# A change to a kernel

A Trainium2 kernel in raw Bass. Each change is traced through the code before it is run; then its result is given, and at the end why.

## The inputs

From the reference program:

~~~python
kernel_name = 'mk_audio_tower_d1_tok_aud1d768_r4_1e7425'
~~~

The reference program's inputs, by name, type and shape:

~~~text
x: float32 [32, 40000]
L0_tok_mel_filters: float32 [40, 51]
L0_tok_dct: float32 [13, 40]
L0_tok_w_proj: float32 [13, 192]
L0_tok_b_proj: float32 [192]
L0_attn_norm1_w: float32 [192]
L0_attn_norm2_w: float32 [192]
L0_attn_wq: float32 [192, 512]
L0_attn_wk: float32 [192, 512]
L0_attn_wv: float32 [192, 192]
L0_attn_wo: float32 [192, 192]
L0_attn_bo: float32 [192]
L0_attn_u_param: float32 [8, 64]
L0_attn_v_param: float32 [8, 64]
L0_attn_w_pos: float32 [8, 64, 32]
L0_attn_w1: float32 [192, 384]
L0_attn_b1: float32 [384]
L0_attn_w2: float32 [384, 192]
L0_attn_b2: float32 [192]
L0_ffn_gate_weight: float32 [16, 192]
L0_ffn_Wg: float32 [16, 768, 192]
L0_ffn_Wu: float32 [16, 768, 192]
L0_ffn_Wd: float32 [16, 192, 768]
L0_ffn_Ws_g: float32 [384, 192]
L0_ffn_Ws_u: float32 [384, 192]
L0_ffn_Ws_d: float32 [192, 384]
~~~

## The kernel

This version passes the check below. Parts that the changes do not touch are left out, as marked.

~~~python
import math
from contextlib import ExitStack
import numpy as np
import concourse.bass as bass
from concourse import mybir
F32 = mybir.dt.float32
F32R = mybir.dt.float32r
ALU = mybir.AluOpType
ACT = mybir.ActivationFunctionType
AX_X = mybir.AxisListType.X
BATCH, AUDIO = 32, 40000
FRAME_LEN, FRAME_STEP = 100, 160
FRAMES = 1 + (AUDIO - FRAME_LEN) // FRAME_STEP
BINS = FRAME_LEN // 2 + 1
MELS, MFCC, D = 40, 13, 192
HEADS, DK = 8, 64
DV = D // HEADS
N_POS = 32
# ... lines 19 to 23 left out
F_EXP = 4 * D
F_SH = F_EXP // 2
TP = 125
NT = FRAMES // TP
KD = 96
NK = D // KD
PAIRS = HEADS // 2
RANGE = 125
ND = 2 * RANGE + 1
NDE = ND + 1
PITCH = 2 * FRAMES - 1
SLOTS = HEADS
VC = 32
QUAD = 128 // VC
ZROWS, ZTIMES = 80, 5
SCALE = 1.0 / math.sqrt(DK)
# ... lines 40 to 45 stand in the diff
    n = np.arange(FRAME_LEN, dtype=np.float64)
    window = 0.54 - 0.46 * np.cos(2.0 * np.pi * n / (FRAME_LEN - 1))
    angle = 2.0 * np.pi * np.outer(n, np.arange(BINS)) / FRAME_LEN
    return (np.concatenate([np.cos(angle), np.sin(angle)], 1) * window[:, None]).astype(np.float32)
def basis_table():
    half = N_POS // 2
    rate = np.exp(np.log(np.float32((FRAMES + 1) / 2.0)) / np.float32(half)).astype(np.float32)
# ... lines 53 to 57 left out
PARTS = ((0, 0, 0), (1, 0, 0), (0, 1, 0), (2, 0, 1), (2, 1, 1))
# ... lines 59 to 65 left out
def sprayed(eng, dst, src, done):
    for rows in SPRAY:
        eng.dma_start(dst[rows], src[rows]).then_inc(done, 16)
def tower(nc, w, hx_d, bias_d, h1_d, xs_d, xnT_d, scT_d, sem, n_batch=BATCH):
    ctx = ExitStack()
    def sb(name, shape, dt=F32):
        return ctx.enter_context(nc.sbuf_tensor("sb_" + name, shape, dt))
    def pb(name, shape):
        return ctx.enter_context(nc.psum_tensor("ps_" + name, shape, F32))
    with ctx:
# ... lines 76 to 85 stand in the diff
        n1w = sb("n1w", [128, 2])
        n2w = sb("n2w", [128, 2])
# ... lines 88 to 94 stand in the diff
        bz = sb("bz", [128, 2, NDE], F32R)
        bb = sb("bb", [TP, NT, 2 * D])
        tiny = sb("tiny", [MELS, 1])
        power = sb("power", [TP, 2 * NT])
# ... lines 99 to 106 stand in the diff
        t_inv = sb("t_inv", [TP, NT])
        t_v = sb("t_v", [TP, 2 * NT])
        t_y = sb("t_y", [TP, 2 * NT])
# ... lines 110 to 116 stand in the diff
        rsb = sb("rsb", [TP, 2, NT, ND])
        bsk = sb("bsk", [TP, 4, NT, FRAMES])
        ssb = sb("ssb", [TP, 2, NT, FRAMES])
        prob = sb("prob", [TP, 2, NT, FRAMES])
        mx = sb("mx", [TP, 2, NT])
        rs = sb("rs", [TP, NT, HEADS])
        rinv = sb("rinv", [TP, NT, HEADS])
# ... lines 124 to 149 left out
        qps = [pb(f"qps{i}", [128, 512]) for i in range(2)]
        tps = pb("tps", [128, 512])
        cps = pb("cps", [128, 512])
        w_ld = sem("w_ld")
# ... lines 154 to 160 stand in the diff
        c_hi = sem("c_hi")
        fr_ld = sem("fr_ld")
        t_mm = sem("t_mm")
        t_ev = sem("t_ev")
        t_ch = sem("t_ch")
        hx_st = sem("hx_st")
        q_mm = sem("q_mm")
        q_ev = [sem(f"q_ev{i}") for i in range(2)]
# ... lines 169 to 190 left out
        d_mm = sem("d_mm")
        d_ev = sem("d_ev")
# ... lines 193 to 206 stand in the diff
            if not isinstance(value, int) or value > 0:
                eng.wait_ge(s, value)
        def q_freed(eng, b, use):
            wait(eng, q_ev[use % 2], 2 * (Q_USES // 2 * b + use // 2))
        def q_count(b, use):
# ... lines 212 to 217 stand in the diff
                return [(i - j) if 0 <= i - j <= last else None for j in range(5)]
            head = min(5, n_batch + 4)
# ... lines 220 to 226 left out
        def bank2(ps, n, rows):
            return ps[0:rows, 0:2 * n].rearrange("p (t n) -> p t n", t=2)
        block = ctx.enter_context(nc.Block())
        @block.sync
# ... lines 231 to 238 stand in the diff
                (n1w[:], w["n1w"]), (n2w[:], w["n2w"]), (b1[:], w["b1"]),
                (ucol[:], w["u"]), (vcol[:], w["v"]),
# ... lines 241 to 255 left out
            sp.wait_ge(z_set, 3)
# ... lines 257 to 259 left out
            for r in range(0, HEADS * FRAMES // ZROWS, ZTIMES):
                sp.dma_start(flat[:, r:r + ZTIMES], zeros[0:ZROWS].rearrange("p (a n) -> p a n", a=1).to_broadcast([ZROWS, ZTIMES, PITCH])).then_inc(zero_st, 16)
            def body(bt, bq, bb_, bc, bd):
# ... lines 263 to 269 stand in the diff
                    br, pair = biases(s, bq, bb_)
                    if br is not None:
                        for h in (2 * pair, 2 * pair + 1):
                            q_evacuated(sp, br, R_USE[h])
                            wait(sp, bsk_ld[h % 4], 32 * (2 * (br - 1) + h // 4 + 1))
                            if isinstance(br, int) and br == 0 and h == 0:
                                sp.wait_ge(zero_st, 16 * (HEADS * FRAMES // ZROWS // ZTIMES))
# ... lines 277 to 292 left out
            def load_bias(b, h):
                wait(sp, r_st[h % 2], 32 * (4 * b + h // 2 + 1))
                wait(sp, s_add, 2 * (HEADS * b + h - 4) + 2)
                base = bias_d[h, 0:1, FRAMES - 1:FRAMES]
                for rows in SPRAY:
                    src = bass.AP(base.tensor, base.offset + (PITCH - 1) * rows.start, [[PITCH - 1, rows.stop - rows.start], [(PITCH - 1) * TP, NT], [1, FRAMES]])
                    sp.dma_start(bsk[rows, h % 4], src).then_inc(bsk_ld[h % 4], 16)
# ... lines 300 to 303 left out
        def _(pool):
            g = nc.gpsimd
# ... lines 306 to 312 stand in the diff
            pool.wait_ge(w_ld, W_LOADS)
            pool.wait_ge(z_set, 7)
            def vz_copy(b, i):
                apart(pool, READY, (q_ev[0], q_count(b, V_USE[0])), (q_ev[1], q_count(b, V_USE[1])),
                      (pv_mm, HEADS * (b - 1) + 4 * i + 4))
                g.tensor_copy(vz[:, :, QUAD * i:QUAD * i + QUAD, 0:DV], vtmp[:, :, i * KD:(i + 1) * KD].rearrange("p t (h n) -> p t h n", h=4)).then_inc(vz_in, 1)
            def body(bt, bq, bb_, bc, bd):
                for s in range(SLOTS):
                    if bc is not None and s == 0:
                        apart(pool, READY, (r_inv, bc + 1), (inv_mm, bc))
                        g.tensor_copy(rinv_w[:].rearrange("p t h n -> p (t h) n"),
                                      rinv[:].rearrange("p t (h n) -> p (t h) n", n=1).to_broadcast([TP, NT * HEADS, VC])).then_inc(r_wide, 1)
                    if bb_ is not None and s == 1:
                        vz_copy(bb_, 1)
                    if bc is not None and s == 1:
                        pool.wait_ge(hxl_ld, 32 * (bc + 1))
                        g.tensor_tensor(hxl[:], hxl[:], bb[:], ALU.add).then_inc(c_hb, 1)
                    if bc is not None and s == 3:
                        pool.wait_ge(c_ch, C_CHAIN * bc + 3)
                        g.tensor_tensor(c_y[:], c_v[:], power[:, 0:NT], ALU.pow).then_inc(c_ch, 1)
                        g.tensor_tensor(xb[:], x1[:], hxl[:, :, 0:D], ALU.add).then_inc(c_xb, 1)
# ... lines 334 to 340 left out
                    if bd is not None and s == 6:
                        pool.wait_ge(d_ev, D_USES * bd + 3)
# ... lines 343 to 349 left out
        def _(act):
            a = nc.scalar
            a.preload_act_table_set(EXP_SET)
# ... lines 353 to 359 stand in the diff
                        p = QK_SLOT[s - 1]
                        act.wait_ge(q_mm, Q_USES * bq + QK_USE[p] + 1)
                        ps = bank2(qps[QK_USE[p] % 2], FRAMES, 128)
                        wait(act, s_mm, HEADS * (bq - 1) + 2 * p + 2)
                        a.activation(qu[:, p], ps[:, 0], ACT.Identity, bias=ucol[:, p:p + 1]).then_inc(q_ev[QK_USE[p] % 2], 1)
                        a.activation(kk[:, p], ps[:, 1], ACT.Copy).then_inc(q_ev[QK_USE[p] % 2], 1)
                    br, pair = biases(s, bq, bb_)
                    if br is not None:
                        for h in (2 * pair, 2 * pair + 1):
                            act.wait_ge(q_mm, Q_USES * br + R_USE[h] + 1)
                            wait(act, r_st[h % 2], 32 * (4 * br + h // 2))
                            a.activation(rsb[:, h % 2], bank2(qps[R_USE[h] % 2], NDE, TP)[:, :, 0:ND], ACT.Copy).then_inc(q_ev[R_USE[h] % 2], 2)
                    if bb_ is not None and s < HEADS:
                        n = HEADS * bb_ + s
                        for t in range(NT):
# ... lines 375 to 379 left out
                            a.activation(prob[:, s % 2, t], ssb[:, s % 2, t], ACT.Exp, bias=mx[:, s % 2, t:t + 1],
                                         scale=-1.0, accum_out=rs[:, t, s:s + 1]).then_inc(p_exp, 1)
                    if bc is not None and s == 0:
                        act.wait_ge(inv_mm, bc + 1)
                        wait(act, ot_ev, bc)
# ... lines 385 to 391 stand in the diff
                        act.wait_ge(c_ev, C_USES * bc + 1)
                        a.activation(junk[:], x1[:, 0], ACT.Square, accum_out=ss[:, 0:1]).then_inc(c_ch, 1)
                        act.wait_ge(c_ch, b0 + 1)
                        a.activation(junk[:], x1[:, 1], ACT.Square, accum_out=ss[:, 1:2]).then_inc(c_ch, 1)
                    if bd is not None and s == 1:
                        act.wait_ge(d_mm, D_USES * bd + 2)
                        a.activation(sige[:], cps[0:TP, 0:NT * EXPERTS].rearrange("p (t n) -> p t n", t=NT), ACT.Exp, scale=-1.0).then_inc(d_ev, 1)
                    if bc is not None and s == 4:
                        act.wait_ge(c_mm, C_USES * bc + 2)
                        ps = bank2(cps, FRAMES, 128)
                        for k in range(2):
                            a.activation(h2sp[:, 0, k], ps[:, k], ACT.Copy, scale=n2w[:, k:k + 1]).then_inc(c_hi, 1)
                    if bc is not None and s == 5:
                        act.wait_ge(c_mm, C_USES * bc + 3)
                        ps = bank2(cps, FRAMES, 128)
                        a.activation(gT[:, 0], ps[:, 0], ACT.Gelu, bias=b1[:, 0:1])
                        a.activation(gT[:, 1], ps[:, 1], ACT.Gelu, bias=b1[:, 1:2]).then_inc(c_ev, 1)
# ... lines 409 to 419 stand in the diff
                        act.wait_ge(c_mm, C_USES * bc + 4)
                        a.activation(gT[:, 2], bank2(cps, FRAMES, 128)[:, 0], ACT.Gelu, bias=b1[:, 2:3]).then_inc(c_ev, 1)
                        a.preload_act_table_set(EXP_SET)
                    if bq is not None and s == 3:
                        for t in range(NT):
                            act.wait_ge(q_mm, Q_USES * bq + V_USE[t] + 1)
                            if t == 0:
# ... lines 427 to 433 stand in the diff
                        for k in range(2):
                            a.activation(hsp[:, 0, k], ps[:, k], ACT.Copy, scale=n1w[:, k:k + 1]).then_inc(t_hi, 1)
            rounds(act, body)
        @block.vector
        def _(dve):
# ... lines 439 to 451 stand in the diff
                    dve.wait_ge(pt_mm, n + 1)
                    wait(dve, pv_mm, n - 1)
                    v.tensor_copy(ptsb[:, h % 2], ptps[:]).then_inc(pt_ev, 1)
            def body(bt, bq, bb_, bc, bd):
                for s in range(SLOTS):
                    if bc is not None and s == 0:
                        dve.wait_ge(p_exp, 2 * HEADS * (bc + 1))
# ... lines 459 to 468 left out
                    if s == 0:
                        pt_copy(bc, HEADS - 1)
                    if s > 0:
                        pt_copy(bb_, s - 1)
                    if bc is not None and s == 1:
                        dve.wait_ge(pv_mm, HEADS * (bc + 1))
# ... lines 475 to 488 stand in the diff
                        v.tensor_tensor(x1[:], bank2(cps, D, TP), hxl[:, :, D:2 * D], ALU.add).then_inc(c_ev, 1)
                    if bc is not None and s == 4:
                        ps = bank2(cps, FRAMES, 128)
                        dve.wait_ge(c_hi, 2 * (bc + 1))
                        for k in range(2):
                            ins = v.scalar_tensor_tensor(out=h2sp[:, 1, k], in0=ps[:, k], scalar=n2w[:, k:k + 1], in1=h2sp[:, 0, k].bitcast(F32),
                                                         op0=ALU.mult, op1=ALU.subtract)
                        ins.then_inc(c_ev, 1)
                    if bd is not None and s == 0:
                        dve.wait_ge(d_mm, D_USES * bd + 1)
                        wait(dve, c_st, 80 * bd)
                        v.tensor_copy(xnT[:], bank2(cps, FRAMES, KD)).then_inc(d_ev, 1)
                    if bc is not None and s == 3:
                        dve.wait_ge(c_ch, C_CHAIN * bc + 2)
                        v.tensor_scalar(c_v[:], ss[:], 1.0 / D, EPS, ALU.mult, ALU.add).then_inc(c_ch, 1)
# ... lines 504 to 507 left out
                    if bd is not None and s == 1:
                        dve.wait_ge(d_ev, D_USES * bd + 2)
                        v.tensor_scalar(sige[:], sige[:], 1.0, None, ALU.add).then_inc(c_sg, 1)
                        dve.wait_ge(c_sg, 2 * bd + 1)
                        v.reciprocal(xs[:, :, 256:SROW], sige[:]).then_inc(c_sg, 1)
                    if bd is not None and s == 6:
                        dve.wait_ge(d_mm, D_USES * bd + 3)
                        wait(dve, scT_st, 16 * bd)
                        v.tensor_copy(scT[:], tps[0:EXPERTS, 0:FRAMES]).then_inc(d_ev, 1)
                    if bc is not None and s == 7:
                        b0 = D_CHAIN * bc
                        wait(dve, c_st, 80 * bc)
                        dve.wait_ge(d_ch, b0 + 6)
                        for t in range(NT):
# ... lines 522 to 528 stand in the diff
                        for t in range(NT):
                            v.bn_aggr(t_mv[:, t], t_stats[:, t]).then_inc(t_ch, 1)
                        dve.wait_ge(t_ch, b0 + 4)
                        v.tensor_scalar(t_v[:, 0:NT], t_mv[:, :, 1], EPS, None, ALU.add).then_inc(t_ch, 1)
# ... lines 533 to 537 left out
                        v.tensor_scalar(t_v[:, NT:2 * NT], t_inv[:], EPS, None, ALU.add).then_inc(t_ch, 1)
                    if bt is not None and s == 6:
# ... lines 540 to 542 left out
                        for t in range(NT):
                            v.tensor_scalar(hx[:, t, D:2 * D], hx[:, t, 0:D], t_mv[:, t, 0:1], t_y[:, t:t + 1], ALU.subtract, ALU.mult).then_inc(t_ch, 1)
# ... lines 545 to 548 left out
                    if bc is not None and s == 6:
                        b0 = D_CHAIN * bc
                        dve.wait_ge(c_mm, C_USES * bc + 5)
                        dve.wait_ge(c_xb, bc + 1)
                        wait(dve, c_st, 80 * bc)
                        v.tensor_tensor(h1[:], bank2(cps, D, TP), xb[:], ALU.add).then_inc(c_ev, 1)
                        dve.wait_ge(c_ev, C_USES * bc + 5)
# ... lines 556 to 561 left out
                        v.tensor_scalar(d_v[:], c_mv[:, :, 1], EPS, None, ALU.add).then_inc(d_ch, 1)
                    if bt is not None and s == 7:
                        ps = bank2(tps, FRAMES, 128)
                        dve.wait_ge(t_hi, 2 * (bt + 1))
                        for k in range(2):
                            ins = v.scalar_tensor_tensor(out=hsp[:, 1, k], in0=ps[:, k], scalar=n1w[:, k:k + 1], in1=hsp[:, 0, k].bitcast(F32),
                                                         op0=ALU.mult, op1=ALU.subtract)
                        ins.then_inc(t_ev, 1)
            rounds(dve, body)
        @block.tensor
# ... lines 572 to 582 stand in the diff
                for k in range(NK):
                    for t in range(NT):
                        ins = nc.tensor.transpose(ps[:, k, t * TP:(t + 1) * TP], src[:, t, k * rows:(k + 1) * rows], ident[0:TP, 0:TP])
                ins.then_inc(s, 1)
            def natural(ps, lhsT, rhs, s):
# ... lines 588 to 592 left out
            def pair_scores(b, p):
                q_evacuated(pe, b, QK_USE[p])
                wait(pe, s_add, 2 * (HEADS * b + 2 * p))
                for t in range(NT):
                    for i in range(2):
                        rows = slice(64 * i, 64 * i + 64)
# ... lines 599 to 610 left out
            def row_inverses(bt, bq, b, bd):
                if b is not None:
                    pe.wait_ge(r_wide, b + 1)
                    if bq is not None:
                        pe.wait_ge(t_ev, T_USES * (bq + 1))
                    elif bd is not None:
                        wait(pe, d_ev, D_USES * bd)
                    wait(pe, inv_ev, b)
# ... lines 619 to 625 stand in the diff
                    h = 2 * p
                    if h % QUAD == 0:
                        pe.wait_ge(vz_in, 2 * b + 1 + h // QUAD)
                    if h == 0:
                        wait(pe, ot_ev, b)
                    pe.wait_ge(pt_ev, HEADS * b + h + 2)
# ... lines 632 to 637 left out
            def body(bt, bq, bb_, bc, bd):
                for s in range(SLOTS):
                    if bb_ is not None and s % 2 == 0:
                        pair_scores(bb_, s // 2)
                    br, pair = biases(s, bq, bb_)
                    if br is not None:
# ... lines 644 to 653 stand in the diff
                    if s > 0:
                        probs_T(bb_, s - 1)
                    if bd is not None and s == 0:
                        pe.wait_ge(d_ch, D_CHAIN * bd + D_CHAIN)
                        pe.wait_ge(c_ev, C_USES * bd + 5)
                        transposes(bank2(cps, FRAMES, KD), xs[:, :, 0:D], d_mm)
                    if bd is not None and s == 1:
                        pe.wait_ge(d_ev, D_USES * bd + 1)
                        natural(cps[0:TP, 0:NT * EXPERTS].rearrange("p (t n) -> p t n", t=NT), xnT, gate, d_mm)
                    if bc is not None and s == 2:
                        if bd is not None:
                            pe.wait_ge(d_ev, D_USES * bd + 2)
                        pe.wait_ge(ot_ev, bc + 1)
                        natural(bank2(cps, D, TP), otsb, wo, c_mm)
                    if bc is not None and s == 4:
                        pe.wait_ge(c_ch, C_CHAIN * bc + C_CHAIN)
                        pe.wait_ge(c_ev, C_USES * bc + 1)
                        transposes(bank2(cps, FRAMES, 128), h2n, c_mm)
# ... lines 672 to 678 stand in the diff
                    if bc is not None and s == 5:
                        pe.wait_ge(c_ev, C_USES * bc + 2)
                        ps = bank2(cps, FRAMES, 128)
                        for j in range(2):
                            col = COLS["w1"][0] + j * 128
                            for k, (wk, xp, xk) in enumerate(PARTS):
                                ins = m(ps[:, j], wsp[:, wk, col:col + 128], h2sp[:, xp, xk], start=k == 0, stop=k == len(PARTS) - 1)
                        ins.then_inc(c_mm, 1)
                    if bc is not None and s == 6:
                        pe.wait_ge(c_ev, C_USES * bc + 4)
                        natural(bank2(cps, D, TP), gT, w2, c_mm)
                    if bt is not None and s in T_SLOT:
                        apart(pe, READY, (t_ev, T_USES * bt + T_SLOT[s]))
                        if T_SLOT[s] == 0:
                            if bc is not None:
                                pe.wait_ge(inv_ev, bc + 1)
                            pe.wait_ge(fr_ld, 16 * (bt + 1))
                            m(tps[0:2 * BINS, 0:FRAMES], dft[:], frames[:], start=True, stop=True).then_inc(t_mm, 1)
# ... lines 697 to 719 stand in the diff
                        q_freed(pe, bq, QK_USE[p])
                        if p == 0:
                            pe.wait_ge(t_ev, T_USES * (bq + 1))
                        ps = bank2(qps[QK_USE[p] % 2], FRAMES, 128)
                        for i in range(2):
                            col = i * HEADS * DK + p * 128
                            for k, (wk, xp, xk) in enumerate(PARTS):
                                ins = m(ps[:, i], wsp[:, wk, col:col + 128], hsp[:, xp, xk], start=k == 0, stop=k == len(PARTS) - 1)
                        ins.then_inc(q_mm, 1)
# ... lines 729 to 733 left out
                    if bc is not None and s == 5:
                        pe.wait_ge(c_ev, C_USES * bc + 3)
                        ps = bank2(cps, FRAMES, 128)
                        col = COLS["w1"][0] + 2 * 128
                        for k, (wk, xp, xk) in enumerate(PARTS):
                            ins = m(ps[:, 0], wsp[:, wk, col:col + 128], h2sp[:, xp, xk], start=k == 0, stop=k == len(PARTS) - 1)
                        ins.then_inc(c_mm, 1)
                    if bq is not None and s == 3:
                        for t in range(NT):
                            q_freed(pe, bq, V_USE[t])
                            for k, (wk, xp, xk) in enumerate(PARTS):
# ... lines 745 to 751 stand in the diff
CHUNK = 500
CHUNKS = TOKENS // CHUNK
# ... lines 754 to 757 left out
BLOCKS = SPAN // TP
SCORE_BITS = 30
LO = 32
# ... lines 761 to 766 left out
def feed_forward(nc, w, h1_d, xnT_d, scT_d, xs_d, idx_d, out_d, sem, n_exp=EXPERTS):
    ctx = ExitStack()
    def sb(name, shape, dt=F32):
        return ctx.enter_context(nc.sbuf_tensor("ff_" + name, shape, dt))
# ... lines 771 to 773 left out
    ME = F_EXP // 128
    HALF = CAPACITY // 2
    HT = HALF // TP
    with ctx:
        ident = sb("ident", [128, 128])
        blocks = sb("blocks", [128, 128])
        before = sb("before", [128, 128])
# ... lines 781 to 803 left out
        wraw = sb("wraw", [128, 2, 2, F_EXP])
        wsp = sb("wsp", [128, 2, 3, F_EXP], F32R)
# ... lines 806 to 825 left out
        tps = tp[:, 0:HALF].rearrange("p (t n) -> p t n", n=TP)
# ... lines 827 to 829 left out
        ini = sem("s_ini")
# ... lines 831 to 848 left out
        w_hi = sem("e_w_hi")
# ... lines 850 to 859 left out
        t_mm = sem("e_t_mm")
        t_ev = sem("e_t_ev")
# ... lines 862 to 877 left out
        def wait(eng, s, value):
            if not isinstance(value, int) or value > 0:
                eng.wait_ge(s, value)
# ... lines 881 to 896 left out
        def _(sp):
            sp.dma_start(sc, scT_d.rearrange("e (c n) -> (e c) n", n=SPAN)).then_inc(sc_ld, 16)
            for i, src in enumerate((w["WsgT"], w["WsuT"])):
                sp.dma_start(s_wraw[:, i, 0], src[0:128]).then_inc(s_ld, 16)
                for half in range(2):
                    sp.dma_start(s_wraw[half * 64:half * 64 + 64, i, 1], src[128:D]).then_inc(s_ld, 16)
            for dst, src in ((s_wd[:], w["WsdT"].rearrange("(k p) n -> p k n", p=128)), (blocks[:], w["blocks"])):
                sp.dma_start(dst, src).then_inc(s_ld, 16)
            def load_gu(e):
                wait(sp, w_lo, WSP * e)
                for i, src in enumerate((w["WgT"], w["WuT"])):
                    one = src[bass.ds(e, 1)].rearrange("a d n -> d (a n)")
                    sp.dma_start(wraw[:, i, 0], one[0:128]).then_inc(wgu_ld, 16)
                    for half in range(2):
                        sp.dma_start(wraw[half * 64:half * 64 + 64, i, 1], one[128:D]).then_inc(wgu_ld, 16)
# ... lines 912 to 920 left out
            def chunk(c, par):
# ... lines 922 to 924 left out
                for half in range(2):
                    sp.dma_start(s_xraw[half * 64:half * 64 + 64, par, 1], xnT_d[128:D, own]).then_inc(x_ld[par], 16)
# ... lines 927 to 929 left out
                    for dst, src in ((before[:], w["before"]), (ident[:], w["ident"]), (iota[:], w["iota"]), (row[:], w["row"]), (tile[:], w["tile"])):
# ... lines 931 to 951 left out
        def _(pool):
# ... lines 953 to 962 left out
            def body(e, more, lists):
                if more:
                    gather(e + 1)
                for t in range(CAP_T):
                    apart(pool, (c_ld, 80), *[(is_ld, 16 * (e + 1)), (sca, 16 * CAP_T * e)] * (t == 0), *[(y_ev, DN * e + t // 2 + 1)] * (t % 2 == 0))
                    g.indirect_dma_start(out_d[:, :], bass.IndirectOffsetOnAxis(idxs[:, t:t + 1], 0), y[:, t], None,
                                         bounds_check=last, compute_op=ALU.add).then_inc(sca, 16)
# ... lines 970 to 972 left out
        def _(act):
            a = nc.scalar
            def high(c, par):
                act.wait_ge(x_ld[par], 24 * (c - par) + 48)
                wait(act, s_h_ev, MS * (c - 1))
                for k in range(2):
                    a.activation(s_xsp[:, par, 0, k], s_xraw[:, par, k], ACT.Copy).then_inc(x_hi, 1)
            def weights_high(e):
                act.wait_ge(wgu_ld, 96 * (e + 1))
                wait(act, gu_mm, 2 * UNITS * e)
                for i in range(2):
                    a.activation(wsp[:, i, 0], wraw[:, i, 0], ACT.Copy).then_inc(w_hi, 1)
                    a.activation(wsp[:, i, 2], wraw[:, i, 1], ACT.Copy).then_inc(w_hi, 1)
            def rows_high(e, j):
                act.wait_ge(t_mm, TR * e + j + 1)
                k, half = j % 2, j // 2
# ... lines 989 to 1022 left out
        def _(dve):
# ... lines 1024 to 1077 left out
            def rows_in(e, j):
                dve.wait_ge(t_mm, TR * e + j + 1)
                k, half = j % 2, j // 2
# ... lines 1081 to 1083 left out
            def weights_low(e, j):
                i, k = j // 2, j % 2
                dve.wait_ge(w_hi, WSP * e + j + 1)
                half = slice(0, 128) if k == 0 else slice(64, 128)
# ... lines 1088 to 1092 left out
            def route(c, place):
                t = thr[:].bitcast(F32)
                half = BLOCKS // 2
# ... lines 1096 to 1119 left out
                if c == SEARCH + 2:
                    if place == 0:
# ... lines 1122 to 1124 left out
                        v.scalar_tensor_tensor(out=run, in0=run, scalar=off[:], in1=hit, op0=ALU.add, op1=ALU.mult).then_inc(r_ch, 1)
                        dve.wait_ge(r_ch, 10)
                        v.tensor_scalar(run, run, -1.0, None, ALU.add).then_inc(r_ch, 1)
                    if place == 1:
                        dve.wait_ge(r_mm, 4)
                        v.tensor_copy(posi[:, 0:half], pps).then_inc(r_ch, 1)
                    if place == 2:
                        dve.wait_ge(r_mm, 5)
                        v.tensor_copy(posi[:, half:BLOCKS], pps).then_inc(r_ch, 1)
# ... lines 1134 to 1162 left out
            for i in range(2):
                for k, half in ((0, slice(0, 128)), (1, slice(64, 128))):
                    dve.wait_ge(s_w_hi, 2 * i + k + 1)
                    v.tensor_tensor(s_wsp[half, i, 1 + k], s_wraw[half, i, k], s_wsp[half, i, 2 * k].bitcast(F32), ALU.subtract).then_inc(s_w_lo, 1)
# ... lines 1167 to 1195 left out
            def body(e, more, lists):
                for n in range(UNITS):
# ... lines 1198 to 1200 left out
                    m, half = n % ME, n // ME
                    v.tensor_tensor(hT[:, m, half * HALF:(half + 1) * HALF], sg[:, n % 2], ups[n % 2][:], ALU.mult).then_inc(h_ev, 1)
# ... lines 1203 to 1223 left out
        def _(pe):
# ... lines 1225 to 1238 left out
            def rows_T(e, j):
                k, half = j % 2, j // 2
                if j == 0:
                    pe.wait_ge(gat, 16 * CAP_T * (e + 1))
                wait(pe, t_ev, TR * e + j)
                for t in range(HT):
                    ins = nc.tensor.transpose(tps[:, t], xg[:, half * HT + t, k * 128:(k + 1) * 128], ident[0:TP, 0:TP])
                ins.then_inc(t_mm, 1)
# ... lines 1247 to 1305 left out
            def body(e, more, lists):
                pe.wait_ge(w_lo, WSP * (e + 1))
                pe.wait_ge(t_ev, TR * (e + 1))
                for n in range(UNITS):
                    m, half = n % ME, n // ME
# ... lines 1311 to 1341 left out
        def sem(name):
            return ctx.enter_context(nc.semaphore(name))
        tower(nc, w, hx_d, bias_d, h1_d, xs_d, xnT_d, scT_d, sem)
        feed_forward(nc, w, h1_d, xnT_d, scT_d, xs_d, idx_d, out_d, sem)
def constants():
    block, part = np.divmod(np.arange(BLOCKS * SPLIT), SPLIT)
    return {
        "ident": np.eye(128, dtype=np.float32), "dft": dft_table(), "basis": basis_table(),
        "blocks": expert_blocks(), "before": expert_before(),
        "iota": np.tile(np.arange(LO, dtype=np.float32), (TP, 1)),
        "row": np.arange(TP, dtype=np.float32)[:, None],
        "tile": np.tile((part * BLOCKS + block).astype(np.float32), (TP, 1)),
    }
def layout(i):
    a, f, t = "L0_attn_", "L0_ffn_", "L0_tok_"
# ... lines 1357 to 1364 stand in the diff
        "b1": i[a + "b1"].reshape(DFF // 128, 128).T,
        "u": i[a + "u_param"].reshape(PAIRS, 128).T, "v": i[a + "v_param"].reshape(PAIRS, 128).T,
        "w_pos": i[a + "w_pos"].reshape(HEADS * DK, N_POS),
        "gateT": i[f + "gate_weight"].T,
        "WsgT": i[f + "Ws_g"].T, "WsuT": i[f + "Ws_u"].T, "WsdT": i[f + "Ws_d"].T,
# ... lines 1370 to 1382 left out
~~~

## The check

Each version is built for the chip and then run in the instruction-level simulator with its race detector on. The run must end, and the outputs must be finite and agree with the reference within bounds. A version can fail by a data race, a semaphore race, a deadlock, NaN or inf, wrong values, a read of memory that it has not written, or a refusal by the build. The simulator fills memory that was never written with NaN and refuses most reads of bytes that still belong to an earlier tile. The race detector takes semaphore waits and drains, with what follows from them, as order. Queue order serves between TensorE's matmuls and transposes, except in the row-tile case below; on another engine it does not order a compute instruction's write after an earlier compute instruction's read, whatever the distance. It also counts as data races, when nothing orders them, two engines on one PSUM bank and 32-partition quadrant, reads included; two matmuls from different row tiles of one tiling mode into one bank and quadrant; and two Pool instructions in which different Q7 cores both read or both write the same 16 partitions, the cores being counted from each operand's start partition. A wait on an engine's compute instruction covers its earlier compute instructions. Most reads of SBUF or PSUM bytes last written under another tensor's name are refused, padding included.

## Change 1, to the kernel above

~~~diff
--- before.py
+++ after.py
@@ -40,6 +40,7 @@
 COLS = {"wq": (0, HEADS * DK), "wk": (HEADS * DK, 2 * HEADS * DK), "wv": (2 * HEADS * DK, 2 * HEADS * DK + D),
         "w1": (2 * HEADS * DK + D, 2 * HEADS * DK + D + DFF)}
 ALL_COLS = 2 * HEADS * DK + D + DFF
+POS_COLS = HEADS * N_POS
 SROW = 2 * 128 + EXPERTS
 EXP_SET = "exp_and_others"
 def dft_table():
@@ -76,10 +77,12 @@
         ident = sb("ident", [128, 128])
         dft = sb("dft", [FRAME_LEN, 2 * BINS])
         mel = sb("mel", [2 * BINS, MELS])
-        dct = sb("dct", [MELS, MFCC])
-        wproj = sb("wproj", [MFCC + 1, D])
+        dct = sb("dct", [MFCC, MELS])
+        wproj = sb("wproj", [MFCC, D])
+        wmel = sb("wmel", [MELS + 1, D])
         wraw = sb("wraw", [128, 2, ALL_COLS])
-        wsp = sb("wsp", [128, 3, ALL_COLS], F32R)
+        wsp = sb("wsp", [128, 3, ALL_COLS + POS_COLS], F32R)
+        wqT = sb("wqT", [128, PAIRS, 256])
         wo = sb("wo", [128, NK, D])
         w2 = sb("w2", [128, DFF // 128, D])
         gate = sb("gate", [KD, NK, EXPERTS])
@@ -88,7 +91,6 @@
         b1 = sb("b1", [128, DFF // 128])
         ucol = sb("ucol", [128, PAIRS])
         vcol = sb("vcol", [128, PAIRS])
-        vmu = sb("vmu", [128, PAIRS])
         wpz = sb("wpz", [128, PAIRS, 2, 2, N_POS])
         cq = sb("cq", [128, PAIRS])
         braw = sb("braw", [128, 2, NDE])
@@ -99,8 +101,7 @@
         zeros = sb("zeros", [TP, PITCH])
         frames = sb("frames", [FRAME_LEN, FRAMES])
         sq = sb("sq", [2 * BINS, FRAMES])
-        logmel = sb("logmel", [MELS, FRAMES])
-        mfcc = sb("mfcc", [MFCC + 1, FRAMES])
+        logmel = sb("logmel", [MELS + 1, FRAMES])
         hx = sb("hx", [TP, NT, 2 * D])
         t_stats = sb("t_stats", [TP, NT, 6])
         t_mv = sb("t_mv", [TP, NT, 2])
@@ -110,7 +111,7 @@
         h1n = sb("h1n", [TP, NT, 256])
         hsp = sb("hsp", [128, 2, 2, FRAMES], F32R)
         qu = sb("qu", [128, PAIRS, FRAMES])
-        qw = sb("qw", [128, FRAMES], F32R)
+        qw = sb("qw", [128, 2, FRAMES], F32R)
         kk = sb("kk", [128, PAIRS, FRAMES])
         vz = sb("vz", [TP, NT, HEADS, VC])
         vtmp = sb("vtmp", [TP, NT, D])
@@ -154,7 +155,8 @@
         READY = (w_ld, W_LOADS)
         z_set = sem("z_set")
         zero_st = sem("zero_st")
-        cq_mm = sem("cq_mm")
+        fold_mm = sem("fold_mm")
+        qw_hi = sem("qw_hi")
         ini = sem("ini")
         w_hi = sem("w_hi")
         t_hi = sem("t_hi")
@@ -193,14 +195,15 @@
         vz_in = sem("vz_in")
         c_st = sem("c_st")
         scT_st = sem("scT_st")
-        T_USES, C_USES, D_USES, Q_USES = 5, 5, 3, 18
+        T_USES, C_USES, D_USES, Q_USES = 4, 5, 3, 16
         T_CHAIN, C_CHAIN, D_CHAIN = 13, 6, 8
         QK_SLOT = {0: 0, 2: 1, 4: 2, 6: 3}
-        T_SLOT = {1: 0, 2: 1, 4: 2, 5: 3}
-        QK_USE = [0, 4, 10, 14]
-        QW_USE = [1, 5, 11, 15]
-        V_USE = [6, 7]
-        R_USE = [2, 3, 8, 9, 12, 13, 16, 17]
+        T_SLOT = {1: 0, 2: 1, 4: 2}
+        QK_USE = [0, 4, 9, 13]
+        QW_USE = [1, 10]
+        QW_SLOT = {1: 0, 5: 1}
+        V_USE = [5, 6]
+        R_USE = [2, 3, 7, 8, 11, 12, 14, 15]
         def biases(s, bq, b):
             return {0: (b, 3), 2: (bq, 0), 4: (bq, 1), 6: (bq, 2)}.get(s, (None, 0))
         def wait(eng, s, value):
@@ -212,6 +215,10 @@
             return 2 * (Q_USES // 2 * b + use // 2 + 1)
         def q_evacuated(eng, b, use):
             wait(eng, q_ev[use % 2], q_count(b, use))
+        def folded(i, k):
+            return (tps, cps)[i][:, k * 128:(k + 1) * 128].rearrange("q (p n) -> q p n", n=N_POS)
+        def pos_cols(rows, slot, i):
+            return wsp[rows, slot, ALL_COLS:ALL_COLS + POS_COLS].rearrange("q (p i n) -> q p i n", i=2, n=N_POS)[:, :, i]
         def rounds(eng, body):
             last = n_batch - 1
             def at(i):
@@ -231,8 +238,8 @@
         def _(sp):
             loads = [
                 (ident[:], w["ident"]), (dft[:], w["dft"]), (mel[0:BINS], w["melT"]),
-                (mel[BINS:2 * BINS], w["melT"]), (dct[:], w["dctT"]),
-                (wproj[0:MFCC], w["w_proj"]), (wproj[MFCC:MFCC + 1], w["b_proj"]),
+                (mel[BINS:2 * BINS], w["melT"]), (dct[:], w["dct"]),
+                (wproj[:], w["w_proj"]), (wmel[MELS:MELS + 1], w["b_proj"]), (wqT[:], w["wqT"].rearrange("(p r) n -> r p n", r=128)),
                 (wo[:], w["wo"].rearrange("(k p) n -> p k n", p=128)),
                 (w2[:], w["w2"].rearrange("(k p) n -> p k n", p=128)),
                 (gate[:], w["gateT"].rearrange("(k p) n -> p k n", p=KD)),
@@ -263,7 +270,7 @@
                 for s in range(SLOTS):
                     if bt is not None and s == 0:
                         if not isinstance(bt, int) or bt > 0:
-                            sp.wait_ge(t_mm, T_USES * bt - 4)
+                            sp.wait_ge(t_mm, T_USES * bt - 3)
                             load_frames(bt)
                     if bb_ is not None and s + 2 < HEADS:
                         load_bias(bb_, s + 2)
@@ -306,7 +313,7 @@
             g.memset(zeros[:], 0.0).then_inc(z_set, 1)
             g.memset(wpz[:], 0.0).then_inc(z_set, 1)
             g.memset(braw[:], 0.0).then_inc(z_set, 1)
-            g.memset(mfcc[:], 1.0).then_inc(z_set, 1)
+            g.memset(logmel[:], 1.0).then_inc(z_set, 1)
             g.memset(vz[:], 0.0).then_inc(z_set, 1)
             g.memset(tiny[:], 1e-6).then_inc(z_set, 1)
             g.memset(power[:], -0.5).then_inc(z_set, 1)
@@ -353,7 +360,11 @@
             act.wait_ge(w_ld, W_LOADS)
             act.wait_ge(z_set, 7)
             for k in range(2):
-                a.activation(wsp[:, 2 * k], wraw[:, k], ACT.Copy).then_inc(w_hi, 1)
+                a.activation(wsp[:, 2 * k, 0:ALL_COLS], wraw[:, k], ACT.Copy).then_inc(w_hi, 1)
+            act.wait_ge(fold_mm, 1)
+            for k in range(2):
+                for i in range(2):
+                    a.activation(pos_cols(slice(0, 128), 2 * k, i), folded(i, k), ACT.Copy).then_inc(w_hi, 1)
             def body(bt, bq, bb_, bc, bd):
                 for s in range(SLOTS):
                     if bq is not None and s - 1 in QK_SLOT:
@@ -385,7 +396,7 @@
                         a.activation(inv_b[:], tps[:, 0:NK * FRAMES].rearrange("p (k n) -> p k n", k=NK), ACT.Copy).then_inc(inv_ev, 1)
                     if bt is not None and s == 3:
                         act.wait_ge(t_mm, T_USES * bt + 2)
-                        a.activation(logmel[:], tps[0:MELS, 0:FRAMES], ACT.Ln, bias=tiny[:, 0:1]).then_inc(t_ev, 1)
+                        a.activation(logmel[0:MELS], tps[0:MELS, 0:FRAMES], ACT.Ln, bias=tiny[:, 0:1]).then_inc(t_ev, 1)
                         a.preload_act_table_set(EXP_SET)
                     if bc is not None and s == 2:
                         b0 = C_CHAIN * bc
@@ -409,11 +420,8 @@
                     if bt is not None and s == 1:
                         act.wait_ge(t_mm, T_USES * bt + 1)
                         a.activation(sq[:], tps[0:2 * BINS, 0:FRAMES], ACT.Square).then_inc(t_ev, 1)
-                    if bt is not None and s == 4:
+                    if bt is not None and s == 5:
                         act.wait_ge(t_mm, T_USES * bt + 3)
-                        a.activation(mfcc[0:MFCC], tps[0:MFCC, 0:FRAMES], ACT.Copy).then_inc(t_ev, 1)
-                    if bt is not None and s == 5:
-                        act.wait_ge(t_mm, T_USES * bt + 4)
                         wait(act, hx_st, 32 * bt)
                         a.activation(hx[:, :, 0:D], bank2(tps, D, TP), ACT.Copy).then_inc(t_ev, 1)
                     if bc is not None and s == 5:
@@ -427,7 +435,7 @@
                                 wait(act, vz_in, 2 * bq)
                             a.activation(vtmp[:, t], qps[V_USE[t] % 2][0:TP, 0:D], ACT.Copy).then_inc(q_ev[V_USE[t] % 2], 2)
                     if bt is not None and s == 7:
-                        act.wait_ge(t_mm, T_USES * bt + 5)
+                        act.wait_ge(t_mm, T_USES * bt + 4)
                         if bq is not None:
                             act.wait_ge(q_mm, Q_USES * bq + QK_USE[-1] + 1)
                         ps = bank2(tps, FRAMES, 128)
@@ -439,13 +447,17 @@
             v = nc.vector
             dve.wait_ge(w_ld, W_LOADS)
             dve.wait_ge(z_set, 7)
-            v.tensor_tensor(vmu[:], vcol[:], ucol[:], ALU.subtract).then_inc(ini, 1)
             v.tensor_copy(bz[:], braw[:]).then_inc(ini, 1)
             for k, half in ((0, slice(0, 128)), (1, slice(64, 128))):
                 dve.wait_ge(w_hi, k + 1)
-                v.tensor_tensor(wsp[half, 1 + k], wraw[half, k], wsp[half, 2 * k].bitcast(F32), ALU.subtract).then_inc(ini, 1)
-            dve.wait_ge(cq_mm, 1)
-            v.tensor_copy(cq[:], tps[:, 0:PAIRS]).then_inc(ini, 1)
+                v.tensor_tensor(wsp[half, 1 + k, 0:ALL_COLS], wraw[half, k], wsp[half, 2 * k, 0:ALL_COLS].bitcast(F32), ALU.subtract).then_inc(ini, 1)
+            dve.wait_ge(fold_mm, 1)
+            v.tensor_copy(cq[:], qps[0][:, 0:PAIRS]).then_inc(ini, 1)
+            v.tensor_copy(wmel[0:MELS], qps[1][0:MELS, 0:D]).then_inc(ini, 1)
+            for k, half in ((0, slice(0, 128)), (1, slice(64, 128))):
+                for i in range(2):
+                    dve.wait_ge(w_hi, 3 + 2 * k + i)
+                    v.tensor_tensor(pos_cols(half, 1 + k, i), folded(i, k)[half], pos_cols(half, 2 * k, i).bitcast(F32), ALU.subtract).then_inc(ini, 1)
             def pt_copy(b, h):
                 if b is not None:
                     n = HEADS * b + h
@@ -475,14 +487,19 @@
                         wait(dve, c_mm, C_USES * (bc - 1) + 1)
                         dve.wait_ge(inv_ev, bc + 1)
                         v.tensor_tensor(otsb[:], otps[:], inv_b[:], ALU.mult).then_inc(ot_ev, 1)
-                    if bq is not None and s - 1 in QK_SLOT:
-                        p = QK_SLOT[s - 1]
-                        use = QW_USE[p]
+                    if bq is not None and s in QW_SLOT:
+                        use = QW_USE[QW_SLOT[s]]
+                        done = 4 * bq + 2 * QW_SLOT[s]
+                        halves = slice(0, 64), slice(64, 128)
                         dve.wait_ge(q_mm, Q_USES * bq + use + 1)
-                        v.tensor_scalar(qw[:], qps[use % 2][:, 0:FRAMES], cq[:, p:p + 1], None, ALU.add).then_inc(q_ev[use % 2], 1)
-                        dve.wait_ge(q_ev[use % 2], q_count(bq, use) - 1)
-                        v.scalar_tensor_tensor(out=qw[64:128], in0=qps[use % 2][64:128, 0:FRAMES], scalar=cq[64:128, p:p + 1],
-                                               in1=qw[64:128].bitcast(F32), op0=ALU.add, op1=ALU.subtract).then_inc(q_ev[use % 2], 1)
+                        for i in range(2):
+                            p = 2 * QW_SLOT[s] + i
+                            v.tensor_scalar(qw[halves[i], i], qps[use % 2][halves[i], 0:FRAMES], cq[halves[i], p:p + 1], None, ALU.add).then_inc(qw_hi, 1)
+                        for i in range(2):
+                            p = 2 * QW_SLOT[s] + i
+                            dve.wait_ge(qw_hi, done + i + 1)
+                            v.scalar_tensor_tensor(out=qw[halves[1 - i], i], in0=qps[use % 2][halves[i], 0:FRAMES], scalar=cq[halves[i], p:p + 1],
+                                                   in1=qw[halves[i], i].bitcast(F32), op0=ALU.add, op1=ALU.subtract).then_inc(q_ev[use % 2], 1)
                     if bc is not None and s == 2:
                         dve.wait_ge(c_mm, C_USES * bc + 1)
                         dve.wait_ge(c_hb, bc + 1)
@@ -522,7 +539,7 @@
                             v.tensor_scalar(xs[:, t, 0:D], h1[:, t], c_mv[:, t, 0:1], d_y[:, t:t + 1], ALU.subtract, ALU.mult).then_inc(d_ch, 1)
                     if bt is not None and s == 5:
                         b0 = T_CHAIN * bt
-                        dve.wait_ge(t_ev, T_USES * bt + 4)
+                        dve.wait_ge(t_ev, T_USES * bt + 3)
                         for t in range(NT):
                             v.bn_stats(t_stats[:, t], hx[:, t, 0:D]).then_inc(t_ch, 1)
                         apart(dve, READY, (t_ch, b0 + 2))
@@ -572,11 +589,16 @@
         def _(pe):
             m = nc.tensor.matmul
             pe.wait_ge(w_ld, W_LOADS)
-            pe.wait_ge(ini, 1)
             for p in range(PAIRS):
-                ins = m(tps[:, p:p + 1], wpz[:, p].rearrange("d r i n -> d (r i n)"), vmu[:, p:p + 1], start=True, stop=True)
-            ins.then_inc(cq_mm, 1)
-            pe.wait_ge(ini, 5)
+                for k in range(2):
+                    for i in range(2):
+                        rows = slice(64 * i, 64 * i + 64)
+                        m(folded(i, k)[:, p], wqT[rows, p, k * 128:(k + 1) * 128], wpz[rows, p, 0, i], start=True, stop=True)
+            m(qps[1][0:MELS, 0:D], dct[:], wproj[:], start=True, stop=True)
+            for p in range(PAIRS):
+                ins = m(qps[0][:, p:p + 1], wpz[:, p].rearrange("d r i n -> d (r i n)"), vcol[:, p:p + 1], start=True, stop=True)
+            ins.then_inc(fold_mm, 1)
+            pe.wait_ge(ini, 9)
             pe.wait_ge(z_set, 7)
             def transposes(ps, src, s):
                 rows = ps.shape[0]
@@ -619,7 +641,7 @@
                     for k in range(NK):
                         for t in range(NT):
                             each = rinv_w[:, t, QUAD * k:QUAD * k + QUAD].rearrange("p h n -> p (h n)")
-                            ins = m(tps[:, k * FRAMES + t * TP:k * FRAMES + (t + 1) * TP], each, ident[0:TP, 0:TP], start=True, stop=True)
+                            ins = nc.tensor.transpose(tps[:, k * FRAMES + t * TP:k * FRAMES + (t + 1) * TP], each, ident[0:TP, 0:TP])
                     ins.then_inc(inv_mm, 1)
             def pair_values(b, p):
                 if b is not None:
@@ -644,10 +666,10 @@
                         for h in (2 * pair, 2 * pair + 1):
                             q_freed(pe, br, R_USE[h])
                             if h % 2 == 0:
-                                q_evacuated(pe, br, QW_USE[pair])
+                                q_evacuated(pe, br, QW_USE[pair // 2])
                             ps = bank2(qps[R_USE[h] % 2], NDE, TP)
                             for t in range(NT):
-                                ins = m(ps[:, t], qw[:, t * TP:(t + 1) * TP], bz[:, h % 2], start=True, stop=True)
+                                ins = m(ps[:, t], qw[:, pair % 2, t * TP:(t + 1) * TP], bz[:, h % 2], start=True, stop=True)
                             ins.then_inc(q_mm, 1)
                     if s == 0:
                         probs_T(bc, HEADS - 1)
@@ -672,7 +694,7 @@
                     if bd is not None and s == 6:
                         pe.wait_ge(c_sg, 2 * bd + 2)
                         if bt is not None:
-                            pe.wait_ge(t_ev, T_USES * bt + 4)
+                            pe.wait_ge(t_ev, T_USES * bt + 3)
                         for t in range(NT):
                             ins = nc.tensor.transpose(tps[0:EXPERTS, t * TP:(t + 1) * TP], xs[:, t, 256:SROW], ident[0:TP, 0:TP])
                         ins.then_inc(d_mm, 1)
@@ -697,23 +719,22 @@
                         if T_SLOT[s] == 1:
                             m(tps[0:MELS, 0:FRAMES], mel[:], sq[:], start=True, stop=True).then_inc(t_mm, 1)
                         if T_SLOT[s] == 2:
-                            m(tps[0:MFCC, 0:FRAMES], dct[:], logmel[:], start=True, stop=True).then_inc(t_mm, 1)
-                        if T_SLOT[s] == 3:
                             ps = bank2(tps, D, TP)
                             for t in range(NT):
-                                ins = m(ps[:, t], mfcc[:, t * TP:(t + 1) * TP], wproj[:], start=True, stop=True)
+                                ins = m(ps[:, t], logmel[:, t * TP:(t + 1) * TP], wmel[:], start=True, stop=True)
                             ins.then_inc(t_mm, 1)
-                    if bq is not None and s - 1 in QK_SLOT:
-                        p = QK_SLOT[s - 1]
-                        use = QW_USE[p]
+                    if bq is not None and s in QW_SLOT:
+                        use = QW_USE[QW_SLOT[s]]
                         q_freed(pe, bq, use)
-                        wait(pe, q_ev[QK_USE[p] % 2], q_count(bq, QK_USE[p]) - 1)
-                        m(qps[use % 2][:, 0:FRAMES], wpz[:, p].rearrange("d r i n -> d (r i n)"), qu[:, p], start=True, stop=True).then_inc(q_mm, 1)
+                        col = ALL_COLS + 128 * QW_SLOT[s]
+                        for k, (wk, xp, xk) in enumerate(PARTS):
+                            ins = m(qps[use % 2][:, 0:FRAMES], wsp[:, wk, col:col + 128], hsp[:, xp, xk], start=k == 0, stop=k == len(PARTS) - 1)
+                        ins.then_inc(q_mm, 1)
                     if bt is not None and s == 7:
                         pe.wait_ge(t_ch, T_CHAIN * bt + T_CHAIN)
                         if bd is not None:
                             pe.wait_ge(d_ev, D_USES * bd + 3)
-                        pe.wait_ge(t_ev, T_USES * bt + 4)
+                        pe.wait_ge(t_ev, T_USES * bt + 3)
                         transposes(bank2(tps, FRAMES, 128), h1n, t_mm)
                     if bq is not None and s in QK_SLOT:
                         p = QK_SLOT[s]
@@ -745,7 +766,7 @@
                                 ins = m(qps[V_USE[t] % 2][0:TP, 0:D], hsp[:, xp, xk, t * TP:(t + 1) * TP], wsp[:, wk, slice(*COLS["wv"])], start=k == 0, stop=k == len(PARTS) - 1)
                             ins.then_inc(q_mm, 1)
             rounds(pe, body)
-W_LOADS = 16 * (15 + 8 + 12 + 2 * NT)
+W_LOADS = 16 * (16 + 8 + 12 + 2 * NT)
 BF16 = mybir.dt.bfloat16
 I32 = mybir.dt.int32
 U32 = mybir.dt.uint32
@@ -1357,8 +1378,9 @@
     framed = i["x"][:, :FRAMES * FRAME_STEP].reshape(BATCH, FRAMES, FRAME_STEP)[:, :, :FRAME_LEN]
     return {
         "frames": framed.transpose(2, 0, 1).reshape(FRAME_LEN, TOKENS),
-        "melT": i[t + "mel_filters"].T, "dctT": i[t + "dct"].T,
+        "melT": i[t + "mel_filters"].T, "dct": i[t + "dct"],
         "w_proj": i[t + "w_proj"], "b_proj": i[t + "b_proj"].reshape(1, D),
+        "wqT": np.concatenate([i[a + "wq"].T, i[a + "wq"].T[:, 128:]], 1),
         "wq": i[a + "wq"], "wk": i[a + "wk"], "wv": i[a + "wv"], "wo": np.pad(i[a + "wo"].reshape(HEADS, DV, D), ((0, 0), (0, VC - DV), (0, 0))).reshape(HEADS * VC, D),
         "w1": i[a + "w1"], "w2": i[a + "w2"], "b2": i[a + "b2"], "bo": i[a + "bo"],
         "n1w": np.stack([i[a + "norm1_w"][:128], np.tile(i[a + "norm1_w"][128:], 2)], 1), "n2w": np.stack([i[a + "norm2_w"][:128], np.tile(i[a + "norm2_w"][128:], 2)], 1),
~~~

### Trace

1. The hunks in order.
 - POS_COLS = 256 is added.
 - dct becomes [13, 40], wproj [13, 192]; wmel [41, 192] and wqT [128, 4, 256] are new; wsp gains 256 columns per slot; vmu goes.
 - logmel grows to 41 rows; mfcc goes; qw becomes [128, 2, 250].
 - Semaphore cq_mm becomes fold_mm; qw_hi is new.
 - T_USES 5 to 4, Q_USES 18 to 16; the T_SLOT, QK_USE, QW_USE, QW_SLOT, V_USE and R_USE tables change.
 - Helpers `folded` (PSUM tps or cps) and `pos_cols` (tail of wsp).
 - Sync: new loads and a new frame wait. Pool: logmel memset replaces mfcc's.
 - Act: prologue copies from tps/cps to wsp; the MFCC evacuation goes.
 - DVE: prologue copies and subtractions; new qw evacuation.
 - PE: prologue folding matmuls; transpose for row inverses; new bias, T and QW matmuls.
 - W_LOADS 15 to 16; `layout` gets dct and wqT.

2. Loads. The removed list entries are dct and two of wproj (3); the added ones are dct, wproj, wmel row 40 and wqT (4). 15 + 1 = 16 matches W_LOADS. wqT in DRAM is [512, 192 + 64], rearranged to [128, 4, 256], which matches its tile. Who writes wpz before PE reads it without `ini`? The Pool memsets it, sync waits `z_set, 3` before its later loads, and PE waits `w_ld, W_LOADS`. The exact wpz loads are left out, but the old code read the same tile behind the same count plus an unrelated DVE increment.

3. Fold matmuls on PE. `m(folded(i, k)[:, p], wqT[rows, p, ...], wpz[rows, p, 0, i], ...)` contracts 64 rows, at partition 0 for i=0 and 64 for i=1. Do two row tiles meet in one bank? i=0 writes tps and i=1 writes cps, each a full [128, 512] fp32 tensor, which is one 2 KiB bank. They do not meet. Each product has start=True and nothing accumulates, so cleared bits do no harm. dct and wproj (K=13) go to qps[1], cq to qps[0]. The last one increments fold_mm, and matmuls complete in order, so fold_mm = 1 covers all.

4. Prologue increments. w_hi: two for raw weights, then (k,i) = (0,0), (0,1), (1,0), (1,1) give 3, 4, 5, 6. DVE waits `3 + 2 * k + i`, the matching numbers. ini: bz 1, two low parts 3, cq 4, wmel 5, four low pos parts 9; PE waits 9. No deadlock: PE's fold needs only w_ld, and Act and DVE need fold_mm.

5. PSUM readers in the prologue. Act reads, after `act.wait_ge(fold_mm, 1)`:
 - w_hi 3: folded(0,0) = tps columns 0:128
 - w_hi 4: folded(1,0) = cps columns 0:128
 - w_hi 5: folded(0,1) = tps columns 128:256
 - w_hi 6: folded(1,1) = cps columns 128:256

 No wait stands between these four. DVE reads folded(0,0) in tps after `dve.wait_ge(w_hi, 3)`, then folded(1,0) in cps after 4. Is Act's third read, of tps, ordered against DVE's first read, of tps? DVE's wait for 3 covers Act only up to its first read. Act waits for nothing that DVE increments before its third read. The two are unordered, on all four quadrants of one bank, at disjoint columns. The same holds for Act's fourth read (cps) against DVE's second (cps). The Trainium skill's PSUM page says that a ScalarE read and a VectorE read of one bank and quadrant collide even at disjoint columns, and the check counts reads. The k=1 reads on DVE are safe for tps from w_hi 5 and for cps from 6, but the k=0 pair is not. The steady code differs: for hsp, `dve.wait_ge(t_hi, 2 * (bt + 1))` lets both Act reads finish before DVE touches the bank. This is a finding.

6. Do the other DVE prologue reads collide? cq from qps[0] and wmel from qps[1] are read by DVE alone, after fold_mm. PE's later writes wait ini 9, which follows w_hi 6, so both readers are done.

7. Values of the fold. pos_cols on slot 0 holds the high part of k=0, slot 1 its low part; slot 2 holds k=1 high, with rows 64:128 replaced by low. wqT columns 192:256 repeat 128:192, so both halves of k=1 carry the same weights, as PARTS needs. The column order (p i n) gives 64 columns a pair; QW slot j takes columns 128j to 128j+127, pairs 2j and 2j+1, as the DVE uses `p = 2 * QW_SLOT[s] + i`. cq now uses vcol alone because the input is no longer qu (which carried u).

8. qw evacuation. For i=0 the high part goes to rows 0:64 and the low to 64:128; for i=1 the reverse. The old sum used high and low under the same bz column, so swapping halves is harmless provided braw's two halves match; its loads are left out, but the old layout needed the same basis for both. In `scalar_tensor_tensor` in0 is PSUM at halves[i], in1 and scalar SBUF at halves[i]: one PSUM tensor input, SBUF operands in one quadrant. Only the output moves by 64 partitions. qw_hi gains 2 per slot, 4 per batch; `done + i + 1` for bq=0 is 1, 2 then 3, 4; for bq=31, 125 to 128.

9. Q numbering. PE's order for one batch: s=0 QK 0; s=1 QW 1; s=2 R 2, 3, QK 4; s=3 V 5, 6; s=4 R 7, 8, QK 9; s=5 QW 10; s=6 R 11, 12, QK 13; next s=0 R 14, 15 before the next QK 0. Sixteen uses, alternating banks. Overwriting qw at use 10 waits q_mm past uses 2, 3, 7, 8; at the next use 1 it waits past 14, 15. Pair 3's read at the next s=0 waits QW use 10. These close.

10. T numbering. Per batch t_ev: sq 1, logmel 2, hx 3, hsp 4. The waits `+ 3` and `t_mm + 4` fit, and frames wait `4 * bt - 3`, the first T use of bt-1. logmel row 40 is written by the Pool memset, and Act's rows 0:40 come after z_set 7. wmel[0:40] is complete at ini 5.

11. Row inverses. `each` is [125, 128], the output [128, 125], the identity [125, 125], all fp32: a legal transpose with the same values. SBUF grows by about 8 KiB per partition; the total cannot be formed because tensors are left out.

12. Weighing. Numbering, values and waits of the steady rounds close. The prologue leaves Act's reads of tps and cps for k=1 unordered with DVE's reads of the same banks for k=0; no semaphore links them on any schedule. Nothing earlier fails, so a race report on tps is forecast as the first failure.

Verdict before the run: it fails with a data race (chance of passing: 5 in 100).

### Result

The version failed with a data race.

~~~text
PsumBankConflict: PSUM bank conflict (core 0): DVE READ(ps_tps) and the earlier Activation READ(ps_tps) both use PSUM bank 6, partitions 0-31, and nothing orders them: the earlier instruction is Activation instruction #5 and engine DVE is only synchronized with Activation instructions through #3.
Prior Instruction I-1016 : ACT Activation out=[dt.float32r@sb_wsp_set+5312:[[5568, 128], [64, 4], [1, 32]]] in=[dt.float32@ps_tps_set+128:[[512, 128], [1, 128]], 0, 1, 0] func=ActivationFunctionType.Copy  update:S[w_hi]++1
Current Instruction I-1879 : DVE TensorTensor wait:S[w_hi]>=3 out=[dt.float32r@sb_wsp_set+3456:[[5568, 128], [64, 4], [1, 32]]] in=[dt.float32@ps_tps_set:[[512, 128], [1, 128]], dt.float32@sb_wsp_set+1600:[[5568, 128], [64, 4], [1, 32]]] op=AluOpType.subtract  update:S[ini]++1
~~~

## Trying a fix

Step 5 found this. The Prior Instruction I-1016 is Act's w_hi 5 copy, tps from column 128; I-1879 is DVE's first subtraction, tps from column 0, behind w_hi 3, hence "through #3" against #5. cps has the same gap. DVE must wait for all six copies.

~~~diff
--- before.py
+++ after.py
@@ -455,7 +455,7 @@
             v.tensor_copy(cq[:], qps[0][:, 0:PAIRS]).then_inc(ini, 1)
             v.tensor_copy(wmel[0:MELS], qps[1][0:MELS, 0:D]).then_inc(ini, 1)
+            dve.wait_ge(w_hi, 6)
             for k, half in ((0, slice(0, 128)), (1, slice(64, 128))):
                 for i in range(2):
-                    dve.wait_ge(w_hi, 3 + 2 * k + i)
                     v.tensor_tensor(pos_cols(half, 1 + k, i), folded(i, k)[half], pos_cols(half, 2 * k, i).bitcast(F32), ALU.subtract).then_inc(ini, 1)
             def pt_copy(b, h):
~~~

At w_hi 6 every Act read of tps and cps has finished, and Act needs only fold_mm, so no deadlock arises. PE still waits ini 9. One doubt remains: vz_copy waits q_ev[0] with V_USE[0] = 5, now odd. Its q_ev[1] count reaches use 7, which Act evacuates after both V copies, so vtmp is covered. Left-out lines keep some risk. Chance of passing: 85 in 100.

The patched version passed the check.

The run confirms that waiting for `w_hi` 6 cures the fault on both banks; the patched version was not run on a chip. "DVE must wait for all six copies" is too strong: the first tps subtraction needs only 5, so its overlap with Act's last cps copy is given up. `vz_copy` still pairs `q_ev[0]` with `V_USE[0]` = 5; its `q_ev[1]` wait covers both V copies, so mending it would be tidying.

## Why change 1 failed

The deciding rule is that two engines on one PSUM bank and quadrant conflict, reads included, whatever the columns. The check and the Trainium skill's PSUM page both state it. The old prologue was safe: Act's copies read only `wraw`, and DVE alone read tps for `cq`. That page measured ScalarE-read with VectorE-read raising PSUM_COLLISION, with colliding readers mostly getting wrong data, so a chip would be harmed whenever the reads overlap.

On a chip. Whether they overlap in this kernel was not run on a chip.

The trace in hindsight. Step 5 decided it and also found the cps pair, which the message did not report; the patch closes both.

Step 2 is false where it calls the old `ini` wait "an unrelated DVE increment": that increment wrote `vmu`, which the removed matmul read, and came after `dve.wait_ge(z_set, 7)`, so it also ordered the wpz memset. The conclusion survives through `sp.wait_ge(z_set, 3)` and w_ld, but rests partly on left-out loads, as step 2 says. Step 8's braw halves also rest on left-out lines.

Step 9 passes over the `vz_copy` pairing that the new `V_USE` numbers shifted; the `q_ev[1]` count, reached at use 7, keeps it safe. The counts ini 9, w_hi 3 to 6 and qw_hi 125 to 128 hold. The pass of the patched version settles the value doubts for the simulator.

To carry over. When two engines touch one PSUM bank and 32-partition quadrant, list each engine's accesses there and check that waits order every pair, one way or the other, not only the access that produced the needed data; read against read counts.
